# A change to a kernel

A Trainium2 kernel in raw Bass. Each change is traced through the code before it is run; then its result is given, and at the end why.

## The inputs

From the reference program:

~~~python
kernel_name = 'mk_xattn_ffn_d2_seqx_r4_b40b0f'
~~~

The reference program's inputs, by name, type and shape:

~~~text
x: float32 [2, 1024, 256]
ctx_1024: float32 [2, 77, 256]
mask_BxS2_bf1: bool [2, 77]
L0_xattn_Wq: float32 [256, 256]
L0_xattn_bq: float32 [256]
L0_xattn_Wk: float32 [256, 256]
L0_xattn_bk: float32 [256]
L0_xattn_Wv: float32 [256, 256]
L0_xattn_bv: float32 [256]
L0_xattn_Wo: float32 [256, 256]
L0_xattn_bo: float32 [256]
L0_xattn_rk_table: float32 [257, 16]
L0_xattn_rv_table: float32 [257, 16]
L0_ffn_router_weight: float32 [8, 256]
L0_ffn_router_bias: float32 [8]
L0_ffn_gate_up_proj: float32 [8, 256, 1024]
L0_ffn_gate_up_bias: float32 [8, 1024]
L0_ffn_down_proj: float32 [8, 512, 256]
L0_ffn_down_bias: float32 [8, 256]
L1_xattn_ln_x_g: float32 [256]
L1_xattn_ln_x_b: float32 [256]
L1_xattn_ln_l_g: float32 [256]
L1_xattn_ln_l_b: float32 [256]
L1_xattn_qn_g: float32 [64]
L1_xattn_kn_g: float32 [64]
L1_xattn_Wq: float32 [256, 1024]
L1_xattn_Wkv: float32 [256, 2048]
L1_xattn_Wout: float32 [1024, 256]
L1_xattn_bout: float32 [256]
L1_ffn_Wg: float32 [256, 8]
L1_ffn_W1: float32 [8, 256, 1024]
L1_ffn_b1: float32 [8, 1024]
L1_ffn_W2: float32 [8, 1024, 256]
L1_ffn_b2: float32 [8, 256]
~~~

## The kernel

This version passes the check below. Parts that the changes do not touch are left out, as marked.

~~~python
from contextlib import ExitStack, contextmanager
import concourse.bass as bass
from concourse import mybir
import numpy as np
F32 = mybir.dt.float32
F32R = mybir.dt.float32r
BF16 = mybir.dt.bfloat16
I32 = mybir.dt.int32
U32 = mybir.dt.uint32
U8 = mybir.dt.uint8
ALU = mybir.AluOpType
ACT = mybir.ActivationFunctionType
AX = mybir.AxisListType
P = 128
BATCH, SEQ, E = 2, 1024, 256
CTX = 77
TOKENS = BATCH * SEQ
TILES = TOKENS // P
EC = E // P
# ... lines 20 to 22 left out
REACH = 128
GROUP = P // D0
GATHERS = 4
TURN = 4
HEAD_GROUPS = H0 // GROUP
BAND = CTX + P - 1
V0 = D0 + 1
NEAR = 2
BANK = 512
NE = 8
TOPK = 2
SLOT_COLS = TOPK * TILES
BLOCKS = TOPK * TOKENS // P + NE
DUMP = TOPK * TOKENS
H1, D1 = 16, 64
KEYS = SEQ + CTX
KT_TILES = SEQ // P + 1
PAIRS = H1 // 2
# ... lines 41 to 47 left out
        self.engine, self.sem, self.n = engine, sem, 0
# ... lines 49 to 54 left out
def layer_norm(nc, name, src, dst, ident, dstT=None, gain=None, shift=None, store=None):
    with phase(nc) as ctx:
        sb = lambda n, s, d=F32: ctx.enter_context(nc.sbuf_tensor(f"{name}_{n}", s, d))
        sem = lambda n: nc.alloc_semaphore(f"{name}_{n}")
# ... lines 59 to 63 left out
        turned = [ctx.enter_context(nc.psum_tensor(f"{name}_turned{i}", [P, EC, P], F32)) for i in range(4)]
# ... lines 65 to 132 left out
def layer0_attention(nc, I, xres, ident):
    with phase(nc) as ctx:
        sb = lambda n, s, d=F32: ctx.enter_context(nc.sbuf_tensor(f"a0_{n}", s, d))
        sem = lambda n: nc.alloc_semaphore(f"a0_{n}")
# ... lines 137 to 149 left out
        with ExitStack() as c2:
            sb2 = lambda n, s, d=F32: c2.enter_context(nc.sbuf_tensor(f"a0p_{n}", s, d))
            sem2 = lambda n: nc.alloc_semaphore(f"a0p_{n}")
# ... lines 153 to 167 left out
            loaded, zeroed, cleared = sem2("loaded"), sem2("zeroed"), sem2("cleared")
            q_done, q_out, k_done, k_out, v_done = (sem2(n) for n in ("q_done", "q_out", "k_done", "k_out", "v_done"))
            step, bias_ready, tails = sem2("step"), sem2("bias_ready"), sem2("tails")
# ... lines 171 to 213 left out
                            ins = nc.tensor.matmul(pq[i % 4][:, :], W["Wq"][:, c, g * P:(g + 1) * P],
                                                   xnT[:, c, n * BANK:(n + 1) * BANK], start=c == 0, stop=c == EC - 1)
# ... lines 216 to 260 left out
        GB = GROUP // 2
        SB = H0 // GB
# ... lines 263 to 271 left out
        prob = sb("prob", [P, 3, CTX, H0])
        near_prob = sb("near_prob", [P, NN, CTX, H0])
        band_prob = sb("band_prob", [P, 2, BAND, H0])
        probT = sb("probT", [P, 2, TURN, P])
        rsum = sb("rsum", [P, H0])
        O = sb("O", [P, H0, D0])
        OT = sb("OT", [P, EC, P])
        yb = sb("yb", [P, E])
        ps = ctx.enter_context(nc.psum_tensor("a0_ps", [P, SB, BANK], F32))
        pt = [ctx.enter_context(nc.psum_tensor(f"a0_pt{i}", [P, TURN, P], F32)) for i in range(2)]
        po = ctx.enter_context(nc.psum_tensor("a0_po", [P, H0, V0], F32))
        py = ctx.enter_context(nc.psum_tensor("a0_py", [P, BANK], F32))
# ... lines 284 to 289 left out
        o_out, ot_done, ot_out, y_done, y_out = (sem(n) for n in ("o_out", "ot_done", "ot_out", "y_done", "y_out"))
        step = sem("step")
# ... lines 292 to 327 left out
        def _(pe):
# ... lines 329 to 348 left out
            def turn(n):
# ... lines 350 to 357 left out
                for j, (h, c) in enumerate(blocks):
                    if c is None:
                        ins = nc.tensor.transpose(pt[n % 2][0:CTX, j, :], prob_of(t)[:, :, h], ident[:, :])
                    else:
                        rows = slice(c * (BAND // 2), (c + 1) * (BAND // 2))
# ... lines 363 to 365 left out
            def weigh(n):
                i, r, blocks = ROUNDS[n]
                t = value_order[i]
                far, b = int(t not in near_tiles), t // (SEQ // P)
                pe.wait_ge(t_out, n + 1)
                if r == 0 and i:
                    pe.wait_ge(o_out, i)
                for j, (h, c) in enumerate(blocks):
                    rhs = vones[:, far, b, h, :] if c is None else rv[:, near_tiles.index(t) % NEAR, c, :]
                    rows = CTX if c is None else BAND // 2
                    ins = nc.tensor.matmul(po[:, h, :], probT[0:rows, n % 2, j, :], rhs,
                                           start=r == 0 and j == 0, stop=True, skip_group_check=True)
                ins.then_inc(pt_used, 1)
# ... lines 379 to 409 left out
        def _(act):
# ... lines 411 to 426 left out
            for n, (i, r, blocks) in enumerate(ROUNDS):
# ... lines 428 to 430 left out
                rows = CTX if blocks[0][1] is None else BAND // 2
# ... lines 432 to 446 left out
        def _(dve):
            s = Steps(dve, step)
            def shift(i):
                t = soft_order[i]
                dve.wait_ge(s_done, i + 1)
                src = ps[:, :, 0:GB * CTX].rearrange("p b (h k) -> p b h k", h=GB)
                if t in near_tiles:
# ... lines 454 to 459 left out
                    src = biased[:, :, :].rearrange("p (b h) k -> p b h k", b=SB)
# ... lines 461 to 467 left out
            def normalise(i):
                dve.wait_ge(pt_used, round_ends[value_order[i]])
                if i:
                    dve.wait_ge(ot_done, i)
                s.after(nc.vector.reciprocal(rsum[:, :], po[:, :, D0]))
                nc.vector.tensor_tensor(O[:, :, :], po[:, :, 0:D0],
                                        rsum[:, :].unsqueeze(2).to_broadcast([P, H0, D0]), ALU.mult).then_inc(o_out, 1)
# ... lines 475 to 490 left out
def route(nc, name, layer, xnT, lists, constants, constants_loaded, refill):
    with phase(nc) as ctx:
        sb = lambda n, s, d=F32: ctx.enter_context(nc.sbuf_tensor(f"{name}_{n}", s, d))
        sem = lambda n: nc.alloc_semaphore(f"{name}_{n}")
        Wr, br, iota, lane, before = constants
# ... lines 496 to 505 left out
        first = sb("first", [P, TILES])
# ... lines 507 to 515 left out
        part = sb("part", [P, 2, SLOT_COLS], I32)
# ... lines 517 to 531 left out
        step, shifted, exps = sem("step"), sem("shifted"), sem("exps")
# ... lines 533 to 561 left out
        def _(dve):
# ... lines 563 to 601 left out
            src, k = 0, 1
            while k < SLOT_COLS:
# ... lines 604 to 606 left out
                src, k = 1 - src, 2 * k
# ... lines 608 to 613 left out
            src, k = 0, 1
            while k < NE:
# ... lines 616 to 618 left out
                src, k = 1 - src, 2 * k
# ... lines 620 to 655 left out
def experts(nc, name, layer, ident, lists, xn_rows, y_rows, up, down, bup, bdown, weights_ready, ff):
# ... lines 657 to 661 left out
    with phase(nc) as ctx:
        sb = lambda n, s, d=F32: ctx.enter_context(nc.sbuf_tensor(f"{name}_{n}", s, d))
        sem = lambda n: nc.alloc_semaphore(f"{name}_{n}")
        ps = lambda n, s: ctx.enter_context(nc.psum_tensor(f"{name}_{n}", s, F32))
# ... lines 666 to 675 left out
        py = ps("py", [P, BANK])
# ... lines 677 to 680 left out
        step, gate_ready, sig_ready = sem("step"), sem("gate_ready"), sem("sig_ready")
# ... lines 682 to 806 left out
def combine(nc, name, gates, y_rows, xres):
    with phase(nc) as ctx:
        got = [ctx.enter_context(nc.sbuf_tensor(f"{name}_got{i}", [P, TOPK, E], F32)) for i in range(4)]
        loaded = [nc.alloc_semaphore(f"{name}_loaded{i}") for i in range(4)]
        added, half = nc.alloc_semaphore(f"{name}_added"), nc.alloc_semaphore(f"{name}_half")
        rows = y_rows[0:DUMP, :].rearrange("(k t p) e -> t p k e", k=TOPK, p=P)
# ... lines 813 to 828 left out
def mixture(nc, I, xres, ident, layer):
# ... lines 830 to 836 left out
    y_rows = nc.dram_tensor(f"{name}_y_rows", [DUMP + BLOCKS * P, E], F32).ap()
    with phase(nc) as ctx:
        gates = ctx.enter_context(nc.sbuf_tensor(f"{name}_gates", [P, TOPK, TILES], F32))
        with ExitStack() as c2:
            sb = lambda n, s, d=F32: c2.enter_context(nc.sbuf_tensor(f"{name}_{n}", s, d))
            sem = lambda n: nc.alloc_semaphore(f"{name}_{n}")
            lists = {"gates": gates, "gather": sb("gather", [P, BLOCKS], U32), "scatter": sb("scatter", [P, BLOCKS], U32),
                     "expert": sb("expert", [P, BLOCKS], I32)}
            constants_loaded, weights_loaded, rows_stored = sem("constants_loaded"), sem("weights_loaded"), sem("rows_stored")
# ... lines 846 to 849 left out
            sb3 = lambda n, s, d=F32: c3.enter_context(nc.sbuf_tensor(f"{name}_{n}", s, d))
# ... lines 851 to 853 left out
            before = sb3("before", [P, P])
# ... lines 855 to 858 left out
            def load_down(sp, experts_):
                for e in experts_:
                    sp.dma_start(down[:, e], I[wdown][e].rearrange("(c p) n -> p c n", p=P)).then_inc(weights_loaded, 16)
            def refill(sp, logits_done, inverse_done):
# ... lines 863 to 867 left out
                sp.dma_start(bdown[:, :, :].rearrange("p e n -> p (e n)"),
                             I[wbdown].to_broadcast([P, NE * E])).then_inc(weights_loaded, 16)
# ... lines 870 to 873 left out
            with nc.Block() as block:
                @block.sync
                def _(sp):
                    for dst, src in constants:
                        sp.dma_start(dst, src).then_inc(constants_loaded, 16)
                    for e in range(NE):
                        sp.dma_start(up[:, e], I[wup][e].rearrange("(c p) n -> p c n", p=P)).then_inc(weights_loaded, 16)
                    sp.dma_start(bup[:, :, :].rearrange("p e n -> p (e n)"),
                                 I[wbup].to_broadcast([P, NE * E * 4])).then_inc(weights_loaded, 16)
# ... lines 883 to 885 left out
            c3.close()
            experts(nc, f"{name}e", layer, ident, lists, xn_rows, y_rows, up, down, bup, bdown,
                    (weights_loaded, 16 * (2 * NE + 2)), ff)
        combine(nc, f"{name}c", gates, y_rows, xres)
# ... lines 890 to 905 stand in the diff
    return (pair, u + by) if u + by < UNITS else (pair.next(), u + by - UNITS)
def all_pairs(engine, body):
    for b in range(BATCH):
        with engine.Fori(0, PAIRS // 2 - 1) as i:
            for r in range(2):
                body(Pair(i * 2 + (b * PAIRS + r), b, i * 2 + r, r))
        for hp in (PAIRS - 2, PAIRS - 1):
            body(Pair(b * PAIRS + hp, b, hp, hp % 2))
def layer1_attention(nc, I, xres, ident):
    with phase(nc) as outer:
        o_rows = nc.dram_tensor("a1_o_rows", [TOKENS, H1 * D1], F32).ap()
        attn = outer.enter_context(ExitStack())
        sb = lambda n, s, d=F32: attn.enter_context(nc.sbuf_tensor(f"a1_{n}", s, d))
# ... lines 919 to 928 stand in the diff
            lat = sb2("lat", [P, TILES, E])
            lat2 = sb2("lat2", [P, TILES, E])
            lng, lnb = sb2("lng", [P, EC]), sb2("lnb", [P, EC])
            cng, cnb = sb2("cng", [P, EC]), sb2("cnb", [P, EC])
# ... lines 933 to 939 stand in the diff
            var, expo, rstd = sb2("var", [CTX, BATCH]), sb2("expo", [CTX, BATCH]), sb2("rstd", [CTX, BATCH])
            cn = sb2("cn", [CTX, BATCH, E])
            pc = c2.enter_context(nc.psum_tensor("a1_pc", [P, EC, BATCH, 128], F32))
            loaded, step, expo_set, var_done, rstd_done = (sem2(n) for n in ("loaded", "step", "expo_set", "var_done", "rstd_done"))
            cn_done, pc_done, ctxT_done, gamma_done = (sem2(n) for n in ("cn_done", "pc_done", "ctxT_done", "gamma_done"))
            with nc.Block() as block:
                @block.sync
                def _(sp):
                    for dst, src in ((lng, "ln_l_g"), (lnb, "ln_l_b"), (cng, "ln_x_g"), (cnb, "ln_x_b")):
                        sp.dma_start(dst[:, :], I[f"L1_xattn_{src}"]).then_inc(loaded, 16)
                    sp.dma_start(qg[:, :], I["L1_xattn_qn_g"]).then_inc(loaded, 16)
                    sp.dma_start(kg[:, :], I["L1_xattn_kn_g"]).then_inc(loaded, 16)
                    sp.dma_start(mask[:, :, :].rearrange("p b k -> p (b k)"),
# ... lines 953 to 961 stand in the diff
                    pool.wait_ge(expo_set, 1)
                    pool.wait_ge(var_done, 1)
                    nc.gpsimd.tensor_tensor(rstd[:, :], var[:, :], expo[:, :], ALU.pow).then_inc(rstd_done, 1)
                @block.vector
# ... lines 966 to 972 stand in the diff
                    s.mark(v.scalar_tensor_tensor(gamma[:, :], qg[:, :], D1 ** -0.5, kg[:, :], ALU.mult, ALU.mult))
                    for b in range(BATCH):
                        s.after(v.bn_stats(stats[:, b, :], c[:, b, :]))
                        s.after(v.bn_aggr(moments[:, b, :], stats[:, b, :]))
                    assert s.n == 2 * BATCH + 4
                    v.tensor_scalar(var[:, :], moments[:, :, 1], LN_EPS, None, ALU.add).then_inc(var_done, 1)
                    dve.wait_ge(rstd_done, 1)
                    for b in range(BATCH):
                        v.tensor_scalar(cn[:, b, :], c[:, b, :], moments[:, b, 0:1], rstd[:, b:b + 1],
                                        ALU.subtract, ALU.mult).then_inc(cn_done, 1)
                @block.tensor
                def _(pe):
                    pe.wait_ge(cn_done, BATCH)
                    for b in range(BATCH):
                        for e in range(EC):
                            ins = nc.tensor.transpose(pc[:, e, b, 0:CTX], cn[:, b, e * P:(e + 1) * P], ident[0:CTX, 0:CTX])
# ... lines 989 to 995 stand in the diff
                                             ACT.Identity, bias=cnb[:, e:e + 1], scale=cng[:, e:e + 1])
            layer_norm(nc, "a1lat", xres, lat, ident)
            layer_norm(nc, "a1ln", lat, lat2, ident, latT, gain=lng, shift=lnb)
            with nc.Block() as block:
                @block.vector
                def _(dve):
# ... lines 1002 to 1004 left out
                    for e in range(EC):
                        x = ctxT[:, e, :].rearrange("p (b k) -> p b k", b=BATCH)
                        y = stand_in[:, e, :].rearrange("p (b k) -> p b k", b=BATCH)
                        first = latT[:, e, :].rearrange("p (b s) -> p b s", b=BATCH)[:, :, 0:1].to_broadcast([P, BATCH, CTX])
                        s.mark(v.tensor_tensor(x, x, maskf[:, :, :], ALU.mult))
                        s.after(v.tensor_tensor(y, first, maskn[:, :, :], ALU.mult))
                        s.after(v.tensor_tensor(x, x, y, ALU.add))
        W2 = KEYS + 1
# ... lines 1013 to 1021 stand in the diff
        kdup = sb("kdup", [P, KT_TILES, 2, 2, D1])
        qdup = sb("qdup", [P, S, 2, 2, D1])
# ... lines 1024 to 1052 stand in the diff
                sp.dma_start(rows[:, :, cols], O[:, pair.parity, :, :]).then_inc(o_stored[pair.parity], 16)
            all_pairs(sp, body)
            for i in range(2):
                sp.wait_ge(o_stored[i], 16 * BATCH * PAIRS // 2 + 16)
        @block.gpsimd
        def _(pool):
# ... lines 1059 to 1075 stand in the diff
                    g_.tensor_tensor(inv[:, :], var[:, :], expo[:, 0:2 * tiles], ALU.pow).then_inc(powered, 1)
                    pool.wait_ge(powered, n * 2 + (j + 1))
                    if not first:
                        pool.wait_ge(filled, count(Pair(pair.g - 1, 0, 0, 0), last, PIECES))
                    for h in range(2):
                        src = nat[:, :, h * D1:(h + 1) * D1]
                        scale = inv[:, :].rearrange("p (t h) -> p t h", h=2)[:, :, h:h + 1].to_broadcast([P, tiles, D1])
                        for d in range(2):
                            ins = g_.tensor_tensor(dup[:, :, h, d, :], src, scale, ALU.mult)
                    ins.then_inc(scaled, 1)
            body(Pair(0, 0, 0, 0), True)
# ... lines 1087 to 1120 stand in the diff
                    if step == "Kc":
                        for h in range(2):
                            ins = t_.transpose(side[:, h * CTX:(h + 1) * CTX], dup[0:CTX, S, h, :, :].rearrange("p a d -> p (a d)"),
                                               ident[0:CTX, 0:CTX])
                    else:
                        h = int(step[1])
                        for j in range(HALF):
                            ins = t_.transpose(side[:, j * P:(j + 1) * P], dup[:, lo + j, h, :, :].rearrange("p a d -> p (a d)"),
                                               ident[:, :])
# ... lines 1130 to 1140 stand in the diff
                        ins = t_.matmul(out[:, lo:hi], q, KHL[:, pair.parity, h, part, lo:hi],
                                        start=part == 0, stop=part == 1)
                    ins.then_inc(bank_filled, 1)
            def turn(pair, u):
                out = slot[u % 2]
# ... lines 1146 to 1192 stand in the diff
                act.wait_ge(filled, count(pair, step, PIECES))
# ... lines 1194 to 1200 stand in the diff
                    if first:
# ... lines 1202 to 1245 stand in the diff
                        v.memset(KHL[:, p, h, part, KEYS:W2].bitcast(F32), 0.0).then_inc(padded, 1)
            for i in range(2):
                v.memset(slot[i][:, 2 * BANK:], 0.0).then_inc(padded, 1)
            def peak(pair, u):
                n = (pair.g * UNITS + u) * 3
                part = part_peak[:, u % 2, :]
                for i, (lo, hi) in enumerate(((0, BANK), (BANK, SEQ), (SEQ, KEYS))):
                    dve.wait_ge(bank_filled, n + (i + 1))
                    v.tensor_reduce(part[:, i:i + 1], slot[u % 2][:, lo:hi], AX.X, ALU.max).then_inc(part_peaked, 1)
# ... lines 1255 to 1299 stand in the diff
            for step in PIECES:
                piece(start, step)
# ... lines 1302 to 1321 stand in the diff
            sem3 = lambda n: nc.alloc_semaphore(f"a1o_{n}")
            OC = H1 * D1 // P
            Wout, bout = sb3("Wout", [P, OC, E]), sb3("bout", [P, E])
            o = sb3("o", [P, 4, H1 * D1])
            oT = sb3("oT", [P, 2, OC, P])
            yb = sb3("yb", [P, 2, E])
            pT = [c3.enter_context(nc.psum_tensor(f"a1o_pT{i}", [P, OC, P], F32)) for i in range(2)]
            py = [c3.enter_context(nc.psum_tensor(f"a1o_py{i}", [P, BANK], F32)) for i in range(2)]
            w_loaded, t_done, t_out, y_done, y_out, added = (sem3(n) for n in ("w_loaded", "t_done", "t_out", "y_done", "y_out", "added"))
            o_loaded = [sem3(f"o_loaded{i}") for i in range(4)]
            with nc.Block() as block:
                @block.sync
                def _(sp):
                    sp.dma_start(Wout[:, :, :], I["L1_xattn_Wout"].rearrange("(c p) n -> p c n", p=P)).then_inc(w_loaded, 16)
                    sp.dma_start(bout[:, :], I["L1_xattn_bout"].to_broadcast([P, E])).then_inc(w_loaded, 16)
# ... lines 1337 to 1341 left out
                def _(pe):
                    def project(t):
                        pe.wait_ge(t_out, t + 1)
                        if t >= 2:
                            pe.wait_ge(y_out, t - 1)
                        for c in range(OC):
                            ins = nc.tensor.matmul(py[t % 2][:, 0:E], oT[:, t % 2, c, :], Wout[:, c, :],
                                                   start=c == 0, stop=c == OC - 1)
                        ins.then_inc(y_done, 1)
                    pe.wait_ge(w_loaded, 32)
# ... lines 1352 to 1362 left out
                def _(act):
                    for t in range(TILES):
# ... lines 1365 to 1367 left out
                        nc.scalar.activation(oT[:, t % 2, :, :], pT[t % 2][:, :, :], ACT.Copy).then_inc(t_out, 1)
# ... lines 1369 to 1384 left out
def lay_out(inputs):
# ... lines 1386 to 1395 left out
    rows = np.clip(np.arange(BAND)[None, :] - (P - 1) - P * np.arange(NEAR)[:, None], -REACH, REACH) + REACH
# ... lines 1397 to 1411 left out
    for n in ("qn_g", "kn_g"):
        out[f"L1_xattn_{n}"] = np.tile(a[f"L1_xattn_{n}"], 2)[:, None]
# ... lines 1414 to 1420 left out
def program(nc, I, out):
    with ExitStack() as ctx:
        xres = ctx.enter_context(nc.sbuf_tensor("xres", [P, TILES, E], F32))
        ident = ctx.enter_context(nc.sbuf_tensor("ident", [P, P], F32))
# ... lines 1425 to 1439 left out
~~~

## The check

Each version is built for the chip and then run in the instruction-level simulator with its race detector on. The run must end, and the outputs must be finite and agree with the reference within bounds. A version can fail by a data race, a semaphore race, a deadlock, NaN or inf, wrong values, a read of memory that it has not written, or a refusal by the build. The simulator fills memory that was never written with NaN and refuses most reads of bytes that still belong to an earlier tile.

## Change 1, to the kernel above

~~~diff
--- before.py
+++ after.py
@@ -890,16 +890,21 @@
 class Pair:
     def __init__(self, g, b, hp, parity):
         self.g, self.b, self.hp, self.parity = g, b, hp, parity
+    def previous(self):
+        return Pair(self.g - 1, self.b, self.hp - 1, 1 - self.parity)
     def next(self):
         if isinstance(self.g, int):
             return Pair(self.g + 1, *divmod(self.g + 1, PAIRS), 1 - self.parity) if self.g + 1 < BATCH * PAIRS else None
         return Pair(self.g + 1, self.b, self.hp + 1, 1 - self.parity)
 UNITS = 2 * (SEQ // P)
+GROUPS = UNITS // 2
+def tile_head(u):
+    return u // 4 * 2 + u % 2, u // 2 % 2
 PIECES = ["Ka", "Kb", "c", "Qa", "Qb", "Va", "K0a", "K0b", "Kc", "K1a", "K1b", "Q0a", "Q1a", "Q0b", "Q1b", "Vb"]
-PROJECTED = ["Ka", "Kb", "c", "Qa", "Qb", "Va", "Vb"]
-KEY_TURNS = ["K0a", "K0b", "Kc", "K1a", "K1b"]
 QUERY_TURNS = ["Q0a", "Q1a", "Q0b", "Q1b"]
-TURNS = KEY_TURNS + QUERY_TURNS
+COPIED = ["Ka", "Kb", "Qa", "Qb"]
+SPLIT = [p for p in PIECES if p not in COPIED + QUERY_TURNS]
+BY_DVE = [p for p in PIECES if p not in COPIED]
 def count(pair, step, steps):
     return pair.g * len(steps) + (steps.index(step) + 1)
 def ahead(pair, u, by):
@@ -919,10 +924,9 @@
         sem = lambda n: nc.alloc_semaphore(f"a1_{n}")
         latT = sb("latT", [P, EC, TOKENS])
         ctxT = sb("ctxT", [P, EC, BATCH * CTX])
-        Wq = sb("Wq", [P, EC, H1 * D1])
-        Wkv = sb("Wkv", [P, EC, 2 * H1 * D1])
         valid = sb("valid", [CTX, BATCH])
         gamma = sb("gamma", [P, 1])
+        maskf = sb("maskf", [P, BATCH, CTX])
         with ExitStack() as c2:
             sb2 = lambda n, s, d=F32: c2.enter_context(nc.sbuf_tensor(f"a1n_{n}", s, d))
             sem2 = lambda n: nc.alloc_semaphore(f"a1n_{n}")
@@ -933,7 +937,7 @@
             qg, kg = sb2("qg", [P, 1]), sb2("kg", [P, 1])
             mask = sb2("mask", [P, BATCH, CTX], U8)
             maskT = sb2("maskT", [CTX, BATCH], U8)
-            maskf, maskn = sb2("maskf", [P, BATCH, CTX]), sb2("maskn", [P, BATCH, CTX])
+            maskn = sb2("maskn", [P, BATCH, CTX])
             stand_in = sb2("stand_in", [P, EC, BATCH * CTX])
             c = sb2("c", [CTX, BATCH, E])
             stats, moments = sb2("stats", [CTX, BATCH, 6]), sb2("moments", [CTX, BATCH, 2])
@@ -953,9 +957,7 @@
                                  I["mask"].to_broadcast([P, BATCH * CTX])).then_inc(loaded, 16)
                     sp.dma_start(maskT[:, :], I["maskT"]).then_inc(loaded, 16)
                     sp.dma_start(c[:, :, :], I["ctx"].rearrange("b k e -> k b e")).then_inc(loaded, 16)
-                    sp.dma_start(Wq[:, :, :], I["L1_xattn_Wq"].rearrange("(c p) n -> p c n", p=P)).then_inc(loaded, 16)
-                    sp.dma_start(Wkv[:, :, :], I["L1_xattn_Wkv"].rearrange("(c p) n -> p c n", p=P)).then_inc(loaded, 16)
-                    sp.wait_ge(loaded, 176)
+                    sp.wait_ge(loaded, 144)
                 @block.gpsimd
                 def _(pool):
                     nc.gpsimd.memset(expo[:, :], -0.5).then_inc(expo_set, 1)
@@ -966,7 +968,7 @@
                 def _(dve):
                     s = Steps(dve, step)
                     v = nc.vector
-                    dve.wait_ge(loaded, 176)
+                    dve.wait_ge(loaded, 144)
                     s.mark(v.tensor_copy(maskf[:, :, :], mask[:, :, :]))
                     s.mark(v.tensor_scalar(maskn[:, :, :], mask[:, :, :], -1.0, 1.0, ALU.mult, ALU.add))
                     s.mark(v.tensor_copy(valid[:, :], maskT[:, :]))
@@ -989,7 +991,7 @@
                     ins.then_inc(pc_done, 1)
                 @block.scalar
                 def _(act):
-                    act.wait_ge(loaded, 176)
+                    act.wait_ge(loaded, 144)
                     act.wait_ge(pc_done, 1)
                     for e in range(EC):
                         nc.scalar.activation(ctxT[:, e, :].rearrange("p (b k) -> p b k", b=BATCH), pc[:, e, :, 0:CTX],
@@ -1013,9 +1015,10 @@
         S = SEQ // P
         KHL = sb("KHL", [P, 2, 2, 2, W2], F32R)
         QHL = sb("QHL", [P, 2, 2, SEQ], F32R)
-        V1 = sb("V1", [P, 2, KT_TILES, 2, D1 + 1])
+        VHL = sb("VHL", [P, 2, KT_TILES, 2, 2, D1], F32R)
+        W = sb("W", [P, 2, 3, EC, P])
         knat, qnat = sb("knat", [P, KT_TILES, P]), sb("qnat", [P, S, P])
-        ksq, qsq = sb("ksq", [P, KT_TILES, P]), sb("qsq", [P, S, P])
+        square = sb("square", [P, KT_TILES, P])
         kvar, qvar = sb("kvar", [P, KT_TILES * 2]), sb("qvar", [P, S * 2])
         kinv, qinv = sb("kinv", [P, KT_TILES * 2]), sb("qinv", [P, S * 2])
         expo = sb("expo", [P, KT_TILES * 2])
@@ -1024,29 +1027,45 @@
         qgam = sb("qgam", [P, BANK])
         npeak = sb("npeak", [P, 2])
         prob = sb("prob", [P, 2, KEYS])
-        probT = sb("probT", [P, 2, KT_TILES, P])
+        probT = sb("probT", [P, 2, 2, KT_TILES, 2, P], F32R)
         part_peak = sb("part_peak", [P, 2, 3])
-        rsum = sb("rsum", [P, 2, 2])
+        latent_sum = sb("latent_sum", [P, 2])
+        masked = sb("masked", [P, CTX])
+        rsum = sb("rsum", [P, 4, 2])
+        fold = sb("fold", [P, D1])
+        OT = sb("OT", [P, 2 * P])
         O = sb("O", [P, 2, S, P])
         slot = [attn.enter_context(nc.psum_tensor(f"a1_slot{i}", [P, 3 * BANK], F32)) for i in range(2)]
         side = attn.enter_context(nc.psum_tensor("a1_side", [P, BANK], F32))
-        po = attn.enter_context(nc.psum_tensor("a1_po", [P, 2, D1 + 1], F32))
+        po = attn.enter_context(nc.psum_tensor("a1_po", [P, BANK], F32))
+        po_t, po_n = po[:, 0:2 * P], po[:, 2 * P:2 * P + 2 * D1]
         filled, act_freed, dve_freed = sem("filled"), sem("act_freed"), sem("dve_freed")
         set_up, padded, squared, meaned, powered, scaled, summed = (
             sem(n) for n in ("set_up", "padded", "squared", "meaned", "powered", "scaled", "summed"))
-        khigh, qhigh, qlow, bank_filled, part_peaked, peaked = (
-            sem(n) for n in ("khigh", "qhigh", "qlow", "bank_filled", "part_peaked", "peaked"))
-        exped, turned, turned_act, turned_dve, weighed, rsum_done, o_out = (
-            sem(n) for n in ("exped", "turned", "turned_act", "turned_dve", "weighed", "rsum_done", "o_out"))
+        high, qhigh, qlow, bank_filled, part_peaked, peaked = (
+            sem(n) for n in ("high", "qhigh", "qlow", "bank_filled", "part_peaked", "peaked"))
+        exped, turned, probT_high, probT_low, row_summed, weighed, OT_out, folded, rsum_done, o_out = (
+            sem(n) for n in ("exped", "turned", "probT_high", "probT_low", "row_summed", "weighed", "OT_out", "folded",
+                             "rsum_done", "o_out"))
         o_stored = [sem(f"o_stored{i}") for i in range(2)]
-        NSET = 6
+        w_loaded = [sem(f"w_loaded{i}") for i in range(2)]
+        NSET = 8
+        HALF = S // 2
         block = attn.enter_context(nc.Block())
         @block.sync
         def _(sp):
+            def load_weights(b_hp, parity):
+                for i, (name, off) in enumerate((("Wq", 0), ("Wkv", 0), ("Wkv", H1 * D1))):
+                    src = I[f"L1_xattn_{name}"].rearrange("(c p) n -> p c n", p=P)
+                    sp.dma_start(W[:, parity, i, :, :], src[:, :, bass.ds(b_hp * P + off, P)]).then_inc(w_loaded[parity], 16)
             for i in range(2):
                 sp.sem_inc(o_stored[i], 16)
+                load_weights(i, i)
             def body(pair):
-                sp.wait_ge(o_out, pair.g * (UNITS // 2) + (UNITS // 2 + 1))
+                if not isinstance(pair.g, int) or pair.g + 2 < BATCH * PAIRS:
+                    sp.wait_ge(filled, count(pair, PIECES[-1], PIECES))
+                    load_weights((pair.hp + 2) % PAIRS if isinstance(pair.g, int) else pair.hp + 2, pair.parity)
+                sp.wait_ge(o_out, pair.g * GROUPS + (GROUPS + 2))
                 rows = o_rows[pair.b * SEQ:(pair.b + 1) * SEQ, :].rearrange("(t p) n -> p t n", p=P)
                 hp = pair.hp
                 cols = bass.ds(hp * P, P)
@@ -1059,17 +1078,21 @@
             g_ = nc.gpsimd
             g_.memset(expo[:, :], -0.5).then_inc(set_up, 1)
             g_.memset(knat[:, KT_TILES - 1, :], 0.0).then_inc(set_up, 1)
-            for p in range(2):
-                for h in range(2):
-                    g_.memset(V1[:, p, 0:S, h, D1:D1 + 1], 1.0).then_inc(set_up, 1)
+            g_.memset(VHL[:, 1].bitcast(F32), 0.0).then_inc(set_up, 1)
+            g_.memset(probT[:, 1].bitcast(F32), 0.0).then_inc(set_up, 1)
+            g_.memset(rsum[:, :, :], 1.0).then_inc(set_up, 1)
+            g_.memset(OT[:, :], 0.0).then_inc(set_up, 1)
             pool.wait_ge(set_up, NSET)
             def body(pair, first):
                 n = pair.g
-                for nat, sq, step in ((knat, ksq, "c"), (qnat, qsq, "Qb")):
-                    pool.wait_ge(act_freed, count(pair, step, PROJECTED))
-                    if not first:
-                        pool.wait_ge(meaned, n * 2)
-                    g_.tensor_tensor(sq[:, :, :], nat[:, :, :], nat[:, :, :], ALU.mult).then_inc(squared, 1)
+                for j, (nat, step) in enumerate(((knat, "c"), (qnat, "Qb"))):
+                    if j == 0:
+                        pool.wait_ge(high, count(pair, step, SPLIT))
+                    else:
+                        pool.wait_ge(act_freed, count(pair, step, COPIED))
+                    if j or not first:
+                        pool.wait_ge(meaned, n * 2 + j)
+                    g_.tensor_tensor(square[:, 0:nat.shape[1], :], nat[:, :, :], nat[:, :, :], ALU.mult).then_inc(squared, 1)
                 for j, (nat, dup, var, inv, last) in enumerate(((knat, kdup, kvar, kinv, "K1b"), (qnat, qdup, qvar, qinv, "Q1b"))):
                     tiles = nat.shape[1]
                     pool.wait_ge(meaned, n * 2 + (j + 1))
@@ -1087,34 +1110,34 @@
             body(Pair(1, 0, 0, 0), False)
             with pool.Fori(2, BATCH * PAIRS) as g:
                 body(Pair(g, 0, 0, 0), False)
-        HALF = S // 2
         @block.tensor
         def _(pe):
             t_ = nc.tensor
-            def project(out, x, W, hp):
+            def project(out, x, i, parity):
                 for c in range(EC):
-                    ins = t_.matmul(out, x[:, c, :], W[:, c, bass.ds(hp, P)], start=c == 0, stop=c == EC - 1)
+                    ins = t_.matmul(out, x[:, c, :], W[:, parity, i, c, :], start=c == 0, stop=c == EC - 1)
                 return ins
             def piece(pair, step):
                 k = PIECES.index(step)
                 if k or not (isinstance(pair.g, int) and pair.g == 0):
                     before = PIECES[k - 1]
                     owner = pair if k else Pair(pair.g - 1, 0, 0, 0)
-                    if before in PROJECTED:
-                        pe.wait_ge(act_freed, count(owner, before, PROJECTED))
+                    if before in COPIED:
+                        pe.wait_ge(act_freed, count(owner, before, COPIED))
                     else:
-                        pe.wait_ge(dve_freed, count(owner, before, TURNS))
-                b, hp = pair.b, pair.hp
+                        pe.wait_ge(dve_freed, count(owner, before, BY_DVE))
+                if k == 0:
+                    pe.wait_ge(w_loaded[pair.parity], (pair.g - pair.parity) * 24 + 48)
+                b, par = pair.b, pair.parity
                 ctx = ctxT[:, :, b * CTX:(b + 1) * CTX]
                 lo = HALF if step.endswith("b") else 0
                 if step == "c":
-                    project(side[0:CTX, 0:P], ctx, Wkv, hp * P)
-                    ins = project(side[0:CTX, P:2 * P], ctx, Wkv, hp * P + H1 * D1)
-                elif step in PROJECTED:
-                    W, off = {"K": (Wkv, 0), "V": (Wkv, H1 * D1), "Q": (Wq, 0)}[step[0]]
+                    project(side[0:CTX, 0:P], ctx, 1, par)
+                    ins = project(side[0:CTX, P:2 * P], ctx, 2, par)
+                elif len(step) == 2 and step != "Kc":
                     for j in range(HALF):
                         t = b * S + lo + j
-                        ins = project(side[:, j * P:(j + 1) * P], latT[:, :, t * P:(t + 1) * P], W, hp * P + off)
+                        ins = project(side[:, j * P:(j + 1) * P], latT[:, :, t * P:(t + 1) * P], "QKV".index(step[0]), par)
                 else:
                     pe.wait_ge(scaled, pair.g * 2 + (1 if step[0] == "K" else 2))
                     dup = kdup if step[0] == "K" else qdup
@@ -1130,11 +1153,11 @@
                 ins.then_inc(filled, 1)
             def score(pair, u):
                 out = slot[u % 2]
-                t, h = divmod(u, 2)
+                t, h = tile_head(u)
                 if u == 0:
-                    pe.wait_ge(dve_freed, count(pair, "K1b", TURNS))
-                if u in (0, 1, 2 * HALF, 2 * HALF + 1):
-                    pe.wait_ge(qlow, count(pair, QUERY_TURNS[u % 2 + (2 if u >= 2 * HALF else 0)], QUERY_TURNS))
+                    pe.wait_ge(dve_freed, count(pair, "K1b", BY_DVE))
+                if u % 2 == 0 and t % HALF == 0:
+                    pe.wait_ge(qlow, count(pair, QUERY_TURNS[h + t // HALF * 2], QUERY_TURNS))
                 q = QHL[:, pair.parity, h, t * P:(t + 1) * P]
                 for lo, hi in ((0, BANK), (BANK, SEQ), (SEQ, W2)):
                     for part in range(2):
@@ -1146,47 +1169,57 @@
                 pe.wait_ge(exped, pair.g * UNITS + (u + 1))
                 for j in range(S):
                     ins = t_.transpose(out[:, j * P:(j + 1) * P], prob[:, u % 2, j * P:(j + 1) * P], ident[:, :])
-                    if j == BANK // P - 1:
+                    if j == HALF - 1:
                         ins.then_inc(turned, 1)
                 t_.transpose(out[0:CTX, SEQ:SEQ + P], prob[:, u % 2, SEQ:KEYS], ident[:, :]).then_inc(turned, 1)
-            def await_copies(pair, u):
-                pe.wait_ge(turned_act, pair.g * UNITS + (u + 1))
-                pe.wait_ge(turned_dve, pair.g * UNITS + (u + 1))
-            def weigh(pair, u):
-                t, h = divmod(u, 2)
-                if u == 0:
-                    pe.wait_ge(act_freed, count(pair, "Vb", PROJECTED))
-                await_copies(pair, u)
-                if h == 0:
-                    pe.wait_ge(o_out, pair.g * S + (t + 1))
+            def weigh(pair, gi, part):
+                if part == 0:
+                    pe.wait_ge(probT_low, (pair.g * GROUPS + gi) * 4 + 5)
+                    pe.wait_ge(o_out, pair.g * GROUPS + (gi + 2))
+                    if gi == 0:
+                        pe.wait_ge(dve_freed, count(pair, "Vb", BY_DVE))
                 for j in range(KT_TILES):
                     rows = P if j < S else CTX
-                    ins = t_.matmul(po[:, h, :], probT[0:rows, u % 2, j, :], V1[0:rows, pair.parity, j, h, :],
-                                    start=j == 0, stop=j == S)
-                ins.then_inc(weighed, 1)
+                    ins = t_.matmul(po_t, VHL[0:rows, pair.parity, j, gi % 2, :, :].rearrange("p a d -> p (a d)"),
+                                    probT[0:rows, gi % 2, part, j, :, :].rearrange("p t q -> p (t q)"),
+                                    start=part == 0 and j == 0, stop=part == 1 and j == S)
+                if part == 1:
+                    ins.then_inc(weighed, 1)
+            def fold_outputs(pair, gi):
+                pe.wait_ge(OT_out, pair.g * GROUPS + (gi + 3))
+                for i in range(2):
+                    ins = t_.matmul(po_n[:, i * D1:(i + 1) * D1], OT[:, i * P:(i + 1) * P], fold[:, :], start=True, stop=True)
+                ins.then_inc(folded, 1)
             start = Pair(0, 0, 0, 0)
             for step in PIECES:
                 piece(start, step)
             pe.wait_ge(padded, 10)
             score(start, 0)
             score(start, 1)
+            pe.wait_ge(set_up, NSET)
             def body(pair):
-                after = pair.next()
+                after, before = pair.next(), pair.previous()
                 for u in range(UNITS):
                     turn(pair, u)
+                    if u % 2 == 0:
+                        fold_outputs(*(pair, u // 2 - 2) if u >= 4 else (before, u // 2 - 2 + GROUPS))
                     if after:
                         piece(after, PIECES[u])
-                    if u > 0:
-                        weigh(pair, u - 1)
+                    weigh(*(pair, u // 2 - 1) if u >= 2 else (before, GROUPS - 1), u % 2)
                     nxt = ahead(pair, u, 2)
                     if nxt[0]:
-                        await_copies(pair, u)
+                        pe.wait_ge(probT_low, (pair.g * UNITS + u) * 2 + 3)
                         score(*nxt)
-                weigh(pair, UNITS - 1)
             all_pairs(pe, body)
+            last = Pair(BATCH * PAIRS - 1, BATCH - 1, PAIRS - 1, (PAIRS - 1) % 2)
+            fold_outputs(last, GROUPS - 2)
+            for part in range(2):
+                weigh(last, GROUPS - 1, part)
+            fold_outputs(last, GROUPS - 1)
         @block.scalar
         def _(act):
             a_ = nc.scalar
+            act.sem_inc(OT_out, 1)
             def piece(pair, step):
                 if step in QUERY_TURNS:
                     return
@@ -1194,7 +1227,7 @@
                 first = isinstance(pair.g, int) and pair.g == 0
                 lo = HALF if step.endswith("b") else 0
                 half = side[:, :].rearrange("p (t h d) -> p t h d", h=2, d=D1)
-                V = V1[:, pair.parity]
+                V = VHL[:, pair.parity]
                 K = knat[:, :, :].rearrange("p t (h d) -> p t h d", h=2)
                 Q = qnat[:, :, :].rearrange("p t (h d) -> p t h d", h=2)
                 if step in ("Ka", "Qa"):
@@ -1202,44 +1235,59 @@
                         act.wait_ge(set_up, NSET)
                     else:
                         act.wait_ge(scaled, pair.g * 2 - (1 if step == "Ka" else 0))
-                if step == "c":
-                    ok = valid[:, pair.b:pair.b + 1]
+                if step in COPIED:
+                    a_.activation((K if step[0] == "K" else Q)[:, lo:lo + HALF], half, ACT.Copy).then_inc(act_freed, 1)
+                elif step == "c":
                     a_.activation(K[0:CTX, S], half[0:CTX, 0], ACT.Copy)
-                    a_.activation(V[0:CTX, S, :, D1], ok.to_broadcast([CTX, 2]), ACT.Copy)
-                    a_.activation(V[0:CTX, S, :, 0:D1], half[0:CTX, 1], ACT.Identity, scale=ok).then_inc(act_freed, 1)
-                elif step in PROJECTED:
-                    dst = {"K": K, "Q": Q}[step[0]][:, lo:lo + HALF] if step[0] != "V" else V[:, lo:lo + HALF, :, 0:D1]
-                    a_.activation(dst, half, ACT.Copy).then_inc(act_freed, 1)
+                    a_.activation(V[0:CTX, S, :, 0], half[0:CTX, 1], ACT.Identity,
+                                  scale=valid[:, pair.b:pair.b + 1]).then_inc(high, 1)
+                elif step[0] == "V":
+                    a_.activation(V[:, lo:lo + HALF, :, 0], half, ACT.Copy).then_inc(high, 1)
                 elif step == "Kc":
                     a_.activation(KHL[:, pair.parity, :, 0, SEQ:KEYS], side[:, 0:2 * CTX].rearrange("p (h k) -> p h k", h=2),
-                                  ACT.Copy).then_inc(khigh, 1)
+                                  ACT.Copy).then_inc(high, 1)
                 else:
-                    a_.activation(KHL[:, pair.parity, int(step[1]), 0, lo * P:lo * P + BANK], side[:, :], ACT.Copy).then_inc(khigh, 1)
+                    a_.activation(KHL[:, pair.parity, int(step[1]), 0, lo * P:lo * P + BANK], side[:, :], ACT.Copy).then_inc(high, 1)
             def exponentials(pair, u):
                 act.wait_ge(peaked, pair.g * UNITS + (u + 1))
-                a_.activation(prob[:, u % 2, :], slot[u % 2][:, 0:KEYS], ACT.Exp, bias=npeak[:, u % 2:u % 2 + 1]).then_inc(exped, 1)
-            def copy(pair, u):
-                act.wait_ge(turned, (pair.g * UNITS + u) * 2 + 1)
-                a_.activation(probT[:, u % 2, 0:BANK // P, :], slot[u % 2][:, 0:BANK].rearrange("p (t q) -> p t q", q=P),
-                              ACT.Copy).then_inc(turned_act, 1)
+                bias = npeak[:, u % 2:u % 2 + 1]
+                a_.activation(prob[:, u % 2, 0:SEQ], slot[u % 2][:, 0:SEQ], ACT.Exp, bias=bias, accum_out=latent_sum[:, u % 2:u % 2 + 1])
+                a_.activation(prob[:, u % 2, SEQ:KEYS], slot[u % 2][:, SEQ:KEYS], ACT.Exp, bias=bias).then_inc(exped, 1)
+            def copy_high(pair, u):
+                n = (pair.g * UNITS + u) * 2
+                for i, (lo, hi) in enumerate(((0, HALF), (HALF, KT_TILES))):
+                    act.wait_ge(turned, n + (i + 1))
+                    a_.activation(probT[:, u // 2 % 2, 0, lo:hi, u % 2, :], slot[u % 2][:, lo * P:hi * P].rearrange("p (t q) -> p t q", q=P),
+                                  ACT.Copy).then_inc(probT_high, 1)
+            def copy_outputs(pair, gi):
+                act.wait_ge(weighed, pair.g * GROUPS + (gi + 2))
+                a_.activation(OT[:, :], po_t, ACT.Copy).then_inc(OT_out, 1)
             start = Pair(0, 0, 0, 0)
             for step in PIECES:
                 piece(start, step)
             exponentials(start, 0)
             def body(pair):
-                after = pair.next()
+                after, before = pair.next(), pair.previous()
                 for u in range(UNITS):
-                    copy(pair, u)
+                    copy_high(pair, u)
                     nxt = ahead(pair, u, 1)
                     if nxt[0]:
                         exponentials(*nxt)
                     if after:
                         piece(after, PIECES[u])
+                    if u % 2:
+                        copy_outputs(*(pair, u // 2 - 1) if u >= 2 else (before, GROUPS - 1))
             all_pairs(act, body)
+            copy_outputs(Pair(BATCH * PAIRS - 1, 0, 0, 0), GROUPS - 1)
         @block.vector
         def _(dve):
             v = nc.vector
-            dve.sem_inc(o_out, 1)
+            dve.sem_inc(probT_low, 1)
+            dve.sem_inc(row_summed, 5)
+            for h in range(2):
+                rows = slice(h * D1, (h + 1) * D1)
+                v.tensor_copy(fold[rows, :], ident[rows, rows]).then_inc(set_up, 1)
+            dve.wait_ge(set_up, NSET)
             for p in range(2):
                 for h in range(2):
                     for part in range(2):
@@ -1255,45 +1303,68 @@
                 dve.wait_ge(part_peaked, n + 3)
                 v.tensor_reduce(npeak[:, u % 2:u % 2 + 1], part, AX.X, ALU.max, negate=True).then_inc(peaked, 1)
             def piece(pair, step):
-                lo = BANK if step.endswith("b") else 0
-                if step in KEY_TURNS:
-                    dve.wait_ge(khigh, count(pair, step, KEY_TURNS))
+                lo = HALF if step.endswith("b") else 0
+                if step in SPLIT:
+                    dve.wait_ge(high, count(pair, step, SPLIT))
                     if step == "Kc":
                         K, src = KHL[:, pair.parity, :, :, SEQ:KEYS], side[:, 0:2 * CTX].rearrange("p (h k) -> p h k", h=2)
-                        v.tensor_tensor(K[:, :, 1], src, K[:, :, 0], ALU.subtract).then_inc(dve_freed, 1)
+                        ins = v.tensor_tensor(K[:, :, 1], src, K[:, :, 0], ALU.subtract)
+                    elif step == "c":
+                        V = VHL[0:CTX, pair.parity, S]
+                        src = side[0:CTX, P:2 * P].rearrange("p (h d) -> p h d", h=2)
+                        ins = v.scalar_tensor_tensor(V[:, :, 1], src, valid[:, pair.b:pair.b + 1], V[:, :, 0], ALU.mult, ALU.subtract)
+                    elif step[0] == "V":
+                        V = VHL[:, pair.parity, lo:lo + HALF]
+                        src = side[:, :].rearrange("p (t h d) -> p t h d", h=2, d=D1)
+                        ins = v.tensor_tensor(V[:, :, :, 1], src, V[:, :, :, 0], ALU.subtract)
                     else:
-                        K = KHL[:, pair.parity, int(step[1]), :, lo:lo + BANK]
-                        v.tensor_tensor(K[:, 1], side[:, :], K[:, 0], ALU.subtract).then_inc(dve_freed, 1)
+                        K = KHL[:, pair.parity, int(step[1]), :, lo * P:lo * P + BANK]
+                        ins = v.tensor_tensor(K[:, 1], side[:, :], K[:, 0], ALU.subtract)
+                    ins.then_inc(dve_freed, 1)
                 elif step in QUERY_TURNS:
                     n = count(pair, step, QUERY_TURNS)
-                    q = QHL[:, pair.parity, int(step[1]), lo:lo + BANK]
+                    q = QHL[:, pair.parity, int(step[1]), lo * P:lo * P + BANK]
                     dve.wait_ge(filled, count(pair, step, PIECES))
                     if step != QUERY_TURNS[0] or not (isinstance(pair.g, int) and pair.g == 0):
                         dve.wait_ge(qlow, n - 1)
                     v.tensor_scalar(qgam[:, :], side[:, :], gamma[:, 0:1], None, ALU.mult).then_inc(dve_freed, 1)
-                    dve.wait_ge(dve_freed, count(pair, step, TURNS))
+                    dve.wait_ge(dve_freed, count(pair, step, BY_DVE))
                     v.tensor_copy(q, qgam[:, :]).then_inc(qhigh, 1)
                     dve.wait_ge(qhigh, n)
                     v.tensor_tensor(q[D1:, :], qgam[D1:, :], q[D1:, :], ALU.subtract).then_inc(qlow, 1)
             def sums(pair, j):
-                sq, var = ((ksq, kvar), (qsq, qvar))[j]
+                var = (kvar, qvar)[j]
                 n = pair.g * 2 + (j + 1)
                 dve.wait_ge(squared, n)
-                v.tensor_reduce(var[:, :], sq[:, :, :].rearrange("p t (h d) -> p (t h) d", h=2), AX.X, ALU.add).then_inc(summed, 1)
+                sq = square[:, 0:(KT_TILES, S)[j], :]
+                v.tensor_reduce(var[:, :], sq.rearrange("p t (h d) -> p (t h) d", h=2), AX.X, ALU.add).then_inc(summed, 1)
                 dve.wait_ge(summed, n)
                 v.tensor_scalar(var[:, :], var[:, :], 1.0 / D1, 1e-16, ALU.mult, ALU.max).then_inc(meaned, 1)
-            def copy(pair, u):
-                dve.wait_ge(turned, (pair.g * UNITS + u) * 2 + 2)
-                v.tensor_copy(probT[:, u % 2, BANK // P:, :], slot[u % 2][:, BANK:SEQ + P].rearrange("p (t q) -> p t q", q=P)
-                              ).then_inc(turned_dve, 1)
-            def normalise(pair, t):
-                dve.wait_ge(weighed, pair.g * UNITS + (2 * t + 2))
-                v.reciprocal(rsum[:, t % 2, :], po[:, :, D1]).then_inc(rsum_done, 1)
-                dve.wait_ge(rsum_done, pair.g * S + (t + 1))
-                if t == 0:
+            def row_sum(pair, u):
+                n = pair.g * UNITS + u
+                dve.wait_ge(exped, n + 1)
+                dve.wait_ge(row_summed, n + 5)
+                v.tensor_tensor_reduce(masked[:, :], prob[:, u % 2, SEQ:KEYS], maskf[:, pair.b, :], 1.0,
+                                       latent_sum[:, u % 2:u % 2 + 1], ALU.mult, ALU.add,
+                                       accum_out=rsum[:, u // 2 % 4, u % 2:u % 2 + 1]).then_inc(row_summed, 1)
+            def copy_low(pair, u, i):
+                lo, hi = ((0, HALF), (HALF, KT_TILES))[i]
+                dve.wait_ge(probT_high, (pair.g * UNITS + u) * 2 + (i + 1))
+                pT = probT[:, u // 2 % 2, :, lo:hi, u % 2, :]
+                v.tensor_tensor(pT[:, 1], slot[u % 2][:, lo * P:hi * P].rearrange("p (t q) -> p t q", q=P), pT[:, 0],
+                                ALU.subtract).then_inc(probT_low, 1)
+            def normalise(pair, gi):
+                n = pair.g * GROUPS + (gi + 3)
+                r = rsum[:, gi % 4, :]
+                dve.wait_ge(row_summed, (pair.g * GROUPS + gi) * 2 + 7)
+                v.reciprocal(r, r).then_inc(rsum_done, 1)
+                dve.wait_ge(rsum_done, n)
+                dve.wait_ge(folded, n)
+                if gi == 0:
                     dve.wait_ge(o_stored[pair.parity], (pair.g - pair.parity) * 8 + 16)
-                v.tensor_tensor(O[:, pair.parity, t, :].rearrange("p (h d) -> p h d", h=2), po[:, :, 0:D1],
-                                rsum[:, t % 2, :].unsqueeze(2).to_broadcast([P, 2, D1]), ALU.mult).then_inc(o_out, 1)
+                t, h = tile_head(2 * gi)
+                v.tensor_tensor(O[:, pair.parity, t:t + 2, h * D1:(h + 1) * D1], po_n.rearrange("p (t d) -> p t d", t=2),
+                                r.unsqueeze(2).to_broadcast([P, 2, D1]), ALU.mult).then_inc(o_out, 1)
             start = Pair(0, 0, 0, 0)
             sums(start, 0)
             sums(start, 1)
@@ -1302,20 +1373,24 @@
             peak(start, 0)
             peak(start, 1)
             def body(pair):
-                after = pair.next()
+                after, before = pair.next(), pair.previous()
                 for u in range(UNITS):
-                    copy(pair, u)
+                    row_sum(pair, u)
+                    copy_low(pair, u, 0)
+                    if u % 2 == 0:
+                        normalise(*(pair, u // 2 - 2) if u >= 4 else (before, u // 2 - 2 + GROUPS))
+                    copy_low(pair, u, 1)
                     if after:
                         piece(after, PIECES[u])
                         if PIECES[u] in ("Qa", "Va"):
                             sums(after, int(PIECES[u] == "Va"))
-                    if u and u % 2 == 0:
-                        normalise(pair, u // 2 - 1)
                     nxt = ahead(pair, u, 2)
                     if nxt[0]:
                         peak(*nxt)
-                normalise(pair, S - 1)
             all_pairs(dve, body)
+            last = Pair(BATCH * PAIRS - 1, 0, 0, (PAIRS - 1) % 2)
+            normalise(last, GROUPS - 2)
+            normalise(last, GROUPS - 1)
         attn.close()
         with ExitStack() as c3:
             sb3 = lambda n, s, d=F32: c3.enter_context(nc.sbuf_tensor(f"a1o_{n}", s, d))
~~~

### Trace

1. Hunks in order.
- Helpers: `previous`, `GROUPS = 8`, `tile_head`, new lists `COPIED`, `SPLIT`, `BY_DVE`; `PROJECTED`, `KEY_TURNS`, `TURNS` go.
- Setup: `Wq` and `Wkv` leave SBUF, `maskf` moves outward, and `loaded` totals change from 176 to 144.
- Buffers: `V1` becomes `VHL` (F32R), `W` holds two parities of weights, `ksq`/`qsq` become one `square`, `probT` gains a part axis, and `latent_sum`, `masked`, `fold`, `OT` are new; `po` becomes one bank split into `po_t` and `po_n`.
- Semaphores: `high`, `probT_high`, `probT_low`, `row_summed`, `OT_out`, `folded`, `w_loaded`; `NSET` is 8.
- SP: streams weights per pair.
- Pool: new memsets, and squares gated on `high` and `act_freed`.
- PE: `piece` waits, `weigh` in two parts, `fold_outputs`.
- ACT: `piece`, split exponentials, `copy_high`, `copy_outputs`.
- DVE: `fold`, `piece`, `sums`, `row_sum`, `copy_low`, `normalise`, loop order.

2. Counts. Removing two DMAs from `loaded` takes 11 × 16 = 176 to 9 × 16 = 144: four from the loop, `qg`, `kg`, `mask`, `maskT`, `c`. That agrees. `set_up`: Pool gives expo, knat, VHL, probT, rsum and OT, which is 6, and DVE gives 2 for `fold`. The total is 8, equal to `NSET`.

3. List lengths. `COPIED` has 4 entries (Ka, Kb, Qa, Qb). `SPLIT` is c, Va, K0a, K0b, Kc, K1a, K1b, Vb: 8. `BY_DVE` is c, Va, the five K turns, the four Q turns and Vb: 12. ACT raises `high` once for every `SPLIT` step; DVE raises `dve_freed` once for every `BY_DVE` step, in `PIECES` order. The totals agree with the waits.

4. Do the weights arrive? SP loads both parities first, each 3 × 16 = 48. PE waits at Ka for `(pair.g - pair.parity) * 24 + 48`: 48 for g=0 and g=1, 96 for g=2, 432 − 48 = 384 for g=14 (14 × 24 + 48), the eighth batch of that parity. A refill follows `filled` ≥ `count(pair, "Vb", PIECES)`, so every matmul that reads that parity has finished. The overwrite is ordered.

5. First trip of the main loop, g=0, u=0, `before` = Pair(-1, 0, -1, 1). `fold_outputs(before, 6)` waits `OT_out` ≥ −8+6+3 = 1, supplied by `act.sem_inc(OT_out, 1)`, and reads zeroed `OT`. `normalise(before, 6)` waits `row_summed` ≥ 3 against the initial 5, and `folded` ≥ 1. `weigh(before, 7, 0)` waits `probT_low` ≥ 1 and `o_out` ≥ 1; it reads `VHL[:, 1]` and `probT[:, 1]`, both memset. These dummy trips have their sources.

6. Could two engines meet in the `po` bank? `weigh` part 0 waits `o_out` for the previous group's normalise; ACT reads `po_t` after `weighed`; the fold waits `OT_out`; DVE reads `po_n` after `folded`. The chain is serial. The fold also lies between a part 1 and the next part 0, never inside an accumulation group, so its `start=True` clears no live partial sum, which matters because the Trainium skill's PSUM page says `first_mm` clears bits over the whole bank.

7. `copy_high` and `copy_low` in one slot: ACT's second copy covers columns 512 to 1151 (banks 1 and 2) while DVE's `copy_low(u, 0)` reads bank 0 after `probT_high`. PE's first `turned` comes at `j == HALF - 1`, column 511, the end of bank 0. Banks are apart.

8. Now the prologue, which runs before any of that. DVE issues, after `fold` and padding:
`sums(start, 0)`, `sums(start, 1)`, then lines 1300 and 1301, `for step in PIECES: piece(start, step)`. The hunk that begins at old line 1255 spans 45 lines and ends on `sums(start, 1)` at 1299, and the piece loop follows it unchanged. The question is whether both sums can finish before any DVE piece has run.

9. `sums(start, 0)`: DVE waits `squared` ≥ 1. Pool for j=0 waits `high` ≥ `count(start, "c", SPLIT)` = 1. PE runs Ka (waiting `w_loaded[0]` ≥ 48), then Kb after `act_freed` ≥ 1, then c after `act_freed` ≥ 2. ACT copies Ka and Kb, then for c writes K and the high V, raising `high` to 1. Pool squares knat, `squared` becomes 1. DVE reduces, `summed` is 1 and `meaned` is 1. This one completes.

10. `sums(start, 1)`: DVE executes `dve.wait_ge(squared, n)` with n = 0 × 2 + 2 = 2. Pool's j=1 square waits `act_freed` ≥ `count(start, "Qb", COPIED)` = 4, then `meaned` ≥ 1, which holds. `act_freed` stands at 2 after Ka and Kb. The other two come from ACT on Qa and Qb, each after `filled` ≥ 4 and ≥ 5.

11. PE's Qa is k = 3, so `before = "c"` and `owner` is start. c is not in `COPIED`, so the branch taken is `pe.wait_ge(dve_freed, count(owner, before, BY_DVE))`, that is `dve_freed` ≥ 1. In the earlier version c was in `PROJECTED` and this wait was on `act_freed`, which ACT alone supplied.

12. Who raises `dve_freed` to 1? Only DVE's `piece`, first for c: `ins.then_inc(dve_freed, 1)` on the `scalar_tensor_tensor` that forms the low V. No ACT, Pool or SP line touches the semaphore, and no initial `sem_inc` on it is printed; DVE's own initial increments are on `probT_low` and `row_summed`. That piece stands behind `sums(start, 1)` on the DVE queue, and the Trainium skill's PSUM page states that the VectorE queue is strict FIFO, so it cannot overtake the blocked wait.

13. The cycle is: DVE waits `squared` = 2 from Pool; Pool waits `act_freed` = 4 from ACT; ACT waits `filled` = 4 from PE; PE waits `dve_freed` = 1 from DVE. Values stay at squared 1, act_freed 2, filled 3, dve_freed 0. Timing has no part in it.

14. Does the steady loop have the same cycle? There DVE does `piece(after, "c")` at u=2, `sums(after, 0)` at u=3 behind Qa, and `sums(after, 1)` at u=5 behind Va. c is freed before either sum, so the loop order is sound. Only the prologue keeps the old order.

15. Remaining places, briefly. `row_sum` waits `row_summed` ≥ n+5, so `masked` is not overwritten early; `rsum` has four group slots and normalise lags by two groups. `latent_sum` is rewritten only after `peaked` for u+2, which DVE raises behind `row_sum(u)`. `tensor_tensor_reduce` takes equal-partition SBUF operands; its argument order is not documented on the Trainium skill's pages. The SBUF total was not formed here.

16. Weighing: no data race or uninitialised read was found ahead of the prologue. The four-engine cycle in steps 10 to 13 is certain on every schedule and is met before the first score. The forecast is a deadlock, with a build refusal over some operand the only visible rival.

Verdict before the run: it deadlocks (chance of passing: 3 in 100).

### Result

The version deadlocked.

~~~text
DeadlockException: Deadlock detected!
simulate(): machine quiescent with 52 timeline(s) still parked — deadlock:
  core 0 I-11428: parked on SemWait { wait: SyncWait { sync_type: semaphore, id: 109, ant_name: Some("a1_filled"), wait_mode: sem_ge_imm, wait_value: Some(4), wait_reg: None }, receive_overhead_ns: 4 }
  core 0 I-13379: parked on SemWait { wait: SyncWait { sync_type: semaphore, id: 114, ant_name: Some("a1_squared"), wait_mode: sem_ge_imm, wait_value: Some(2), wait_reg: None }, receive_overhead_ns: 7 }
  core 0 I-21385: parked on SemWait { wait: SyncWait { sync_type: semaphore, id: 109, ant_name: Some("a1_filled"), wait_mode: sem_ge_reg, wait_value: None, wait_reg: Some("SP_tmp_5693") }, receive_overhead_ns: 0 }
  core 0 I-5856: parked on SemWait { wait: SyncWait { sync_type: semaphore, id: 110, ant_name: Some("a1_act_freed"), wait_mode: sem_ge_imm, wait_value: Some(4), wait_reg: None }, receive_overhead_ns: 8 }
[cut]
~~~

## Trying a fix

Steps 10 to 13 found it: `a1_squared` at 2 is the wait of `sums(start, 1)`, `a1_act_freed` at 4 is Pool's, and `a1_filled` at 4 fits ACT's Qa. The message is cut before PE's `dve_freed`. DVE's prologue must free c before that second sum.

~~~diff
--- before.py
+++ after.py
@@ -1367,8 +1367,8 @@
                                 r.unsqueeze(2).to_broadcast([P, 2, D1]), ALU.mult).then_inc(o_out, 1)
             start = Pair(0, 0, 0, 0)
-            sums(start, 0)
-            sums(start, 1)
             for step in PIECES:
                 piece(start, step)
+                if step in ("Qa", "Va"):
+                    sums(start, int(step == "Va"))
             peak(start, 0)
             peak(start, 1)
~~~

DVE now frees c, then reduces the keys at Qa and the queries after Va, as its main loop does. Va needs only `act_freed` at 4, so Pool's second square gets its inputs, and both sums precede K0a, which needs `scaled`. Counts and space are unchanged. The loop and tail counts also close when recounted. The remaining risk is a fault the deadlock hid: a race in the two-part weighing or the operands of `tensor_tensor_reduce`. Chance of passing: 80 in 100.

The patched version passed the check.

The pass confirms that running piece c ahead of both sums breaks the cycle on DVE's queue, and that the deadlock hid no second fault that this check sees. The patched version was not run on a chip. It cures the fault: the same calls run in another order, with no added wait or semaphore. The change stays whole, and the code shows no other place to mend, since the main loop already placed its sums this way.

## Why change 1 failed

The deciding rule is the one that step 12 cites: VectorE's queue is strict FIFO, so an increment queued behind a blocked wait cannot rescue that wait. Before the change the same prologue order was safe, because c was in `PROJECTED` and PE's wait after it was on `act_freed`, which ACT supplied without DVE. A chip would hang too (not run): the semaphore cycle does not depend on timing.

The trace in hindsight. The forecast was right. Steps 8 to 13 decided it, with step 11 naming the moved wait, and they hold. Recounted: 9 × 16 = 144; `SPLIT` 8 and `BY_DVE` 12; at g=14, 14 × 24 + 48 = 384. The standing values in step 13, such as `filled` at 3 and `dve_freed` at 0, follow from the code and are not printed. Step 15 left the `tensor_tensor_reduce` argument order and the SBUF total open, and step 16 a build refusal: the failing version reached the simulator, and the patched version, which leaves those lines alone, passed.

To carry over. When a buffer's release moves from one engine's semaphore to another's, trace the new releasing engine's prologue as well as its loop: nothing queued ahead of the first release may wait on work that the release unblocks.
